# A change to a kernel

A Trainium2 kernel in raw Bass. Each change is traced through the code before it is run; then its result is given, and at the end why.

## The inputs

From the reference program:

~~~python
kernel_name = 'mk_hybrid_d1_jaxref_r8_b96e72'
~~~

The reference program's inputs, by name, type and shape:

~~~text
L0_attn_a_input_data: float32 [16, 256, 128]
L0_attn_a_qk: float32 [128, 128]
L0_attn_a_ov: float32 [128, 128]
L0_attn_b_ln1_g: float32 [128]
L0_attn_b_ln1_b: float32 [128]
L0_attn_b_w_in: float32 [128, 512]
L0_attn_b_w_conv: float32 [256, 4]
L0_attn_b_b_conv: float32 [256]
L0_attn_b_w_xproj: float32 [256, 96]
L0_attn_b_w_dt: float32 [64, 256]
L0_attn_b_b_dt: float32 [256]
L0_attn_b_A_log: float32 [256, 16]
L0_attn_b_Dp: float32 [256]
L0_attn_b_w_out: float32 [256, 128]
L0_attn_b_ln2_g: float32 [128]
L0_attn_b_ln2_b: float32 [128]
L0_attn_b_w_ff1: float32 [128, 512]
L0_attn_b_b_ff1: float32 [512]
L0_attn_b_w_ff2: float32 [512, 128]
L0_attn_b_b_ff2: float32 [128]
L0_ffn_Wg: float32 [128, 8]
L0_ffn_W1: float32 [8, 128, 256]
L0_ffn_W2: float32 [8, 256, 128]
~~~

## The kernel

This version passes the check below. Parts that the changes do not touch are left out, as marked.

~~~python
from contextlib import ExitStack
import concourse.bass as bass
from concourse import mybir
P = 128
ALU = mybir.AluOpType
ACT = mybir.ActivationFunctionType
AX = mybir.AxisListType.X
F32 = mybir.dt.float32
BF16 = mybir.dt.bfloat16
I32 = mybir.dt.int32
EPS = 1e-5
MASKED = -1e30
DIGITS = 15
class Chain:
    def __init__(self, eng, sem):
        self.eng, self.sem = eng, sem
        self.base, self.i, self.per, self.trips, self.k = 0, None, 0, 0, 0
    def loop(self, i, per, trips):
        self.base += self.k
        self.i, self.per, self.trips, self.k = i, per, trips, 0
    def end(self):
        assert self.k == self.per, (self.k, self.per)
        self.base += self.per * self.trips
        self.i, self.k = None, 0
    def step(self, ins):
        ins.then_inc(self.sem, 1)
        self.k += 1
    def wait(self):
        at = self.base + self.k
        self.eng.wait_ge(self.sem, at if self.i is None else self.i * self.per + at)
    def link(self, ins):
        self.step(ins)
        self.wait()
def hybrid_kernel(nc, x_in, qk, ov, ln1_g, ln1_b, w_in, w_conv, b_conv, w_xproj, w_dt, b_dt, A_log, Dp, w_out,
                  ln2_g, ln2_b, w_ff1, b_ff1, w_ff2, b_ff2, Wg, W1, W2, out, normed_rows, routed_out):
    B, S, D = x_in.shape
    T = B * S
    NT = T // P
    E = Wg.shape[1]
    F = W1.shape[2]
    FC = F // P
    CAP = max(1, T // E)
    RT = (T + E * (P - 1)) // P
    DI, TAPS = w_conv.shape
    NB = DI // P
    N = A_log.shape[1]
    R = w_dt.shape[0]
    FF = w_ff1.shape[1]
    FFC = FF // P
    G = 512
    NG = T // G
    GT = G // P
    GB = G // S
    PAD = TAPS - 1
    SP_ = S + PAD
    PR = R + 2 * N
    R8 = 8
    WIDE = 96
    LOW = 6
    assert NT * E == 256 and RT % 6 == 3 and FF == 2 * DI and TAPS == GT and S == 2 * P
    with ExitStack() as ctx:
        def sb(name, shape, dt=F32):
            return ctx.enter_context(nc.sbuf_tensor(name, shape, dt))
        def sem(name):
            return ctx.enter_context(nc.semaphore(name))
        bank = [ctx.enter_context(nc.psum_tensor(f"bank{k}", [P, 512], F32)) for k in range(4)]
        decay_ps = ctx.enter_context(nc.psum_tensor("decay_ps", [P, 2, NB, G], F32))
        bank += [decay_ps[:, s, b, :] for s in range(2) for b in range(NB)]
        bank = [b[:, :] for b in bank]
        X = sb("X", [P, NT, D])
# ... lines 71 to 78 left out
        XN = r_zs[:, 0, :].rearrange("p (j d) -> p j d", j=NT)
# ... lines 80 to 84 left out
        Y = r_zs[:, 1, :].rearrange("p (j d) -> p j d", j=NT)
        XA = r_delta[:, 0, :].rearrange("p (j d) -> p j d", j=NT)
# ... lines 87 to 96 left out
        work = sb("work", [P, max(6144, 2048 + B * SP_)])
        def carve(at, *shape):
            n = 1
            for k in shape:
                n *= k
            names = " ".join("abcd"[:len(shape)])
            v = work[:, at:at + n]
            if len(shape) > 1:
                v = v.rearrange(f"p ({names}) -> p {names}", **dict(zip("abcd", shape)))
            return v
        xn_a = carve(0, 2, 2, P)
        xT_a = carve(512, 2, S)
        uv_a = carve(1024, 2, 512)
        sc_a = carve(2048, 2, 384)
        pr_a = carve(2816, 2, 384)
        pT_a = carve(3584, 2, 384)
        xs = carve(0, 2, GT, P)
# ... lines 114 to 147 left out
        ident = sb("ident", [P, P])
# ... lines 149 to 184 left out
        rs, nmr, rs2, nmr2 = factor[:, 0], offset[:, 0], factor[:, 1], offset[:, 1]
# ... lines 186 to 198 left out
        B_T = sb("B_T", [P, NT, N])
# ... lines 200 to 224 left out
        s_x = [sem(f"s_x{q}") for q in range(4)]
# ... lines 226 to 231 left out
        a_xT = sem("a_xT")
# ... lines 233 to 236 left out
        a_exp = sem("a_exp")
        a_pT_ps = sem("a_pT_ps")
        a_pT = sem("a_pT")
        a_out_ps = sem("a_out_ps")
        a_fin = sem("a_fin")
# ... lines 242 to 244 left out
            def __init__(self, tag):
                self.xs = sem(f"{tag}_xs")
                self.ps = sem(f"{tag}_ps")
                self.xT = sem(f"{tag}_xT")
# ... lines 249 to 276 left out
        ffn = [Ffn(0), Ffn(1)]
# ... lines 278 to 322 left out
        def col(v, axis=1):
            return v.unsqueeze(axis)
        def over_tiles(v):
            return col(v, 2).broadcast_to([P, E, NT])
        def over_experts(v):
            return col(v, 1).broadcast_to([P, E, NT])
        def by_tile(v):
            return v.rearrange("p e j -> p j e")
        c_rows = routed_out[0:N * T // D, :].rearrange("(n a) d -> n (a d)", n=N)
        STEPS = NG * N
        def tokens_of(g):
            return slice(g * G, (g + 1) * G)
        def rows(routed, i):
            return routed[bass.ds(i * (3 * P), 3 * P), :].rearrange("(k p) d -> p k d", p=P)
        def slot(i, kind):
            return i % 2 * 2 * GT + kind * GT
        def apart(eng, semaphore, value):
            eng.wait_ge(semaphore, value)
            eng.sem_inc(s_passed, 1)
        block = ctx.enter_context(nc.Block())
        N_WEIGHTS = 18
        X1_BANK = (3, 1)
        SUM_LAG = 3
        DU_TURNS = (9, 11, 13, 15)
        OUT_BANK = 4
        HIDDEN_BANK = (2, 6, 7, 1)
        BEHIND = 3
        Y_LAG = 2
        Y_TURNS = (4, 6)
        GATES = (4, 6)
        FIRST = 1
        ATT_LOOP = (B - 4) // 2
        @block.sync
        def _(sp):
            for q in range(4):
                a, b = q * NT // 4, (q + 1) * NT // 4
                sp.dma_start(X[:, a:b, :], x_tiles[:, a:b, :]).then_inc(s_x[q], 16)
            sp.dma_start(qk_s[:, :], qk).then_inc(s_attn_w, 16)
            sp.dma_start(ov_s[:, :], ov).then_inc(s_attn_w, 16)
            def experts(n):
                sp.dma_start(W1s, W1.rearrange("e d f -> d e f")).then_inc(s_experts[n], 16)
                for c in range(FC):
                    sp.dma_start(W2s[:, :, c, :], W2[:, c * P:(c + 1) * P, :].rearrange("e p d -> p e d")).then_inc(
                        s_experts[n], 16)
            experts(0)
            def ld(dst, src):
                sp.dma_start(dst, src).then_inc(s_weights, 16)
# ... lines 370 to 386 left out
            def keep_normed(f):
                sp.wait_ge(f.turn.xs, NG)
                sp.dma_start(normed_rows.rearrange("(j p) d -> p j d", p=P), XN).then_inc(f.kept, 16)
            def routed_tiles(f):
                def store(i):
                    sp.wait_ge(f.y, i + 2)
                    sp.dma_start(rows(routed_out, i), ry).then_inc(f.stored, 16)
                sp.sem_inc(f.stored, 16)
                with sp.Fori(0, RT // 3) as i:
                    store(i)
# ... lines 397 to 416 left out
            for g in range(NG):
                a, b = g * GT, (g + 1) * GT
                sp.wait_ge(ffn[1].added, g + 1)
                sp.dma_start(out_tiles[:, a:b, :], X[:, a:b, :]).then_inc(s_out, 16)
            sp.wait_ge(s_out, 16 * NG)
        @block.gpsimd
        def _(pool):
            ch = Chain(pool, g_chain)
            def slot_tables():
                pool.iota(places, [[1, P], [0, R8]], base=0, channel_multiplier=0,
                          allow_small_or_imprecise_dtypes=True).then_inc(s_tables, 1)
                pool.iota(tiles_k, [[1, RT], [0, R8]], base=0, channel_multiplier=0,
                          allow_small_or_imprecise_dtypes=True).then_inc(s_tables, 1)
# ... lines 430 to 462 left out
            ch.step(pool.affine_select(out=blocks, in_=blocks, compare_op=ALU.is_ge, fill=0.0, base=0,
                                       pattern=[[-pairs, P // pairs], [0, pairs]], channel_multiplier=1))
            ch.wait()
            ch.step(pool.affine_select(out=blocks, in_=blocks, compare_op=ALU.is_ge, fill=0.0, base=pairs - 1,
                                       pattern=[[pairs, P // pairs], [0, pairs]], channel_multiplier=-1))
            ch.wait()
            pool.sem_inc(s_const, 1)
            def routed(f):
# ... lines 471 to 481 left out
                for j in range(NT):
                    pool.indirect_dma_start(out=Y[:, j, :], out_offset=None, in_=routed_out,
                                            in_offset=bass.IndirectOffsetOnAxis(ap=pos[:, j:j + 1],
                                                                                axis=0)).then_inc(
                                                f.gathered[j // GT], 16)
            routed(ffn[0])
            for m in range(STEPS):
                pool.wait_ge(c_h, m + 1)
# ... lines 490 to 494 left out
            slot_tables()
            routed(ffn[1])
        @block.scalar
        def _(act):
            ch = Chain(act, a_chain)
            A = nc.scalar.activation
            act.preload_act_table(ACT.Exp)
            def attend(n, c=0):
                s = (n + c) % 2 if isinstance(n, int) else c % 2
                def has(k):
                    return not isinstance(n, int) or 0 <= n + c + k < B
                if has(-1):
                    act.wait_ge(a_pT_ps, n + c)
                    A(pT_a[:, 1 - s], bank[7 - s][:, 0:384], ACT.Copy).then_inc(a_pT, 1)
                if has(0):
                    act.wait_ge(a_max, (n * 2) + (2 * c + 2))
                    A(pr_a[:, s, 0:P], sc_a[:, s, 0:P], ACT.Exp, scale=-1.0, bias=nmax[:, s, 0:1],
                      accum_out=psum_e[:, s, 0:1])
                    A(pr_a[:, s, P:P + S], sc_a[:, s, P:P + S], ACT.Exp, scale=-1.0, bias=nmax[:, s, 1:2],
                      accum_out=psum_e[:, s, 1:2]).then_inc(a_exp, 1)
                if has(1):
                    act.wait_ge(a_uv_ps, n + (c + 2))
                    A(uv_a[:, 1 - s, 0:S], bank[3 - s][:, 0:S], ACT.Copy).then_inc(a_uv, 1)
                    A(uv_a[:, 1 - s, S:2 * S], bank[3 - s][:, S:2 * S], ACT.Copy)
            for n in range(-1, FIRST):
                attend(n)
            with act.Fori(0, ATT_LOOP) as i:
                for c in range(2):
                    attend(i * 2, FIRST + c)
            for n in range(FIRST + 2 * ATT_LOOP, B + 1):
                attend(n)
            def kept_logits(f, g):
                act.wait_ge(f.logits, g + 1)
                A(logits_s[:, :, g * GT:(g + 1) * GT],
                  bank[7][:, 0:GT * WIDE].rearrange("p (q w) -> p w q", w=WIDE)[:, 0:E, :],
                  ACT.Copy).then_inc(f.logits_s, 1)
            def normed_tokens(f):
                for g in range(NG):
                    act.wait_ge(f.turn.ps, g + 1)
                    A(xsT[:, g % 2], bank[g % 4], ACT.Copy).then_inc(f.turn.xT, 1)
                    if g > 0:
                        kept_logits(f, g - 1)
                kept_logits(f, NG - 1)
            def route_ffn(f):
                act.wait_ge(f.shifted, 1)
                A(pe, pe, ACT.Exp).then_inc(f.exps, 1)
                act.wait_ge(f.hot_tile, 1)
                A(tile_ids[:, 0], hot_tile, ACT.Copy, scale=rows_p[:, 0:1]).then_inc(f.tile_ids, 1)
                act.preload_act_table(ACT.Gelu)
                def tiles(i):
                    for s in range(3):
                        act.wait_ge(f.h_ps, i * 3 + (s + 1))
                        A(rhT[:, s], bank[s][:, 0:F], ACT.Gelu).then_inc(f.h, 1)
                with act.Fori(0, RT // 3) as i:
                    tiles(i)
# ... lines 550 to 555 left out
            def second_block(g):
                act.wait_ge(m_conv, g + 1)
                A(xm[:, 1, g * G:(g + 1) * G], conv_sum[:, g % 2], ACT.Silu, bias=bconv_s[:, 1:2]).then_inc(m_x1, 1)
            def turned_group(g):
                act.wait_ge(m_turn.ps, g + 1)
                A(xaT[:, g * GB:(g + 1) * GB, PAD:SP_], bank[0].rearrange("p (q t) -> p q t", q=GB), ACT.Identity,
                  scale=g1[:, 0:1], bias=b1[:, 0:1]).then_inc(m_turn.xT, 1)
            def mixer_rows(g):
                act.wait_ge(m_factors, g + 1)
                if g > 1:
                    act.wait_ge(m_turn.ps, g - 1)
                for q in range(GT):
                    j = g * GT + q
                    last = A(xs[:, g % 2, q, :], X[:, j, :], ACT.Identity, scale=rs2[:, j:j + 1],
                             bias=nmr2[:, j:j + 1])
                last.then_inc(m_turn.xs, 1)
            act.wait_ge(s_prepared, 3 + NB)
            mixer_rows(0)
            turned_group(0)
            mixer_rows(1)
            for g in range(NG):
# ... lines 577 to 583 left out
                act.wait_ge(m_x1_ps, g + 1)
                A(conv_sum[:, g % 2], bank[X1_BANK[g % 2]], ACT.Copy, scale=wconv_s[:, PAD:TAPS]).then_inc(m_taps, 1)
                act.wait_ge(m_z_ps, g + 1)
                for b in range(NB):
# ... lines 588 to 596 left out
            with act.Fori(0, NG // 2) as i:
                ch.loop(i, 2 * (NB + 1), NG // 2)
                for s in range(2):
# ... lines 600 to 605 left out
                    last.then_inc(m_raw, 1)
                    ch.wait()
                    ch.link(A(ln_part[s], ln_part[s], ACT.Exp, scale=-1.0))
                    A(ln_part[s], ln_part[s], ACT.Ln, bias=one_c[:, 0:1]).then_inc(m_soft, 1)
# ... lines 610 to 612 left out
            def turned_du(g, k):
                act.wait_ge(c_uT_ps, g * GT + (k + 1))
                A(duT[:, g % 2, k], bank[3][:, 0:DI], ACT.Copy).then_inc(c_uT, 1)
            def turned_y(g):
                act.wait_ge(c_y, (g + 1) * N)
                if g > 0:
                    act.wait_ge(c_yd, NB * g)
                A(yT[g][:, 0:2], bank[0].rearrange("p (k d) -> p k d", k=2), ACT.Copy)
                A(yT[g][:, 2:4], bank[1].rearrange("p (k d) -> p k d", k=2), ACT.Copy).then_inc(c_yT, 1)
            def scaled(m):
                g, n = m // N, m % N
                if m > 1:
                    act.wait_ge(c_dBu, m - 1)
                if n == 0:
                    act.wait_ge(c_uT, (g + 1) * (GT - 1))
                for k in range(GT - 1):
                    last = A(dBuT[m % 2][:, k, :], duT[:, g % 2, k], ACT.Copy, scale=B_T[:, g * GT + k, n:n + 1])
                last.then_inc(c_scaled, 1)
# ... lines 631 to 653 left out
            def mixed_rows(g):
                act.wait_ge(d_factors, g + 1)
                for q in range(GT):
                    at = slot(g, 0) + q
                    last = A(xs_d[:, q, :], XA[:, g * GT + q, :], ACT.Identity, scale=rs2[:, at:at + 1],
                             bias=nmr2[:, at:at + 1])
                last.then_inc(d_turn.xs, 1)
            def mixed_turned(g):
                act.wait_ge(d_turn.ps, g + 1)
                A(xsT_d, bank[5], ACT.Identity, scale=g2[:, 0:1], bias=b2[:, 0:1]).then_inc(d_turn.xT, 1)
            def hidden(g):
                for c in range(FFC):
                    act.wait_ge(d_h_ps, g * FFC + (c + 1))
                    A(hT[:, c], bank[HIDDEN_BANK[c]], ACT.Gelu_apprx_tanh, bias=bff1_s[:, c:c + 1]).then_inc(d_h, 1)
            def tokens_turned(g):
                act.wait_ge(f.turn.ps, g + 1)
                A(xsT[:, 1], bank[OUT_BANK], ACT.Copy).then_inc(f.turn.xT, 1)
            def kept(g):
                act.wait_ge(f.logits, g + 1)
                A(logits_s[:, :, g * GT:(g + 1) * GT],
                  bank[3][:, 0:GT * WIDE].rearrange("p (q w) -> p w q", w=WIDE)[:, 0:E, :],
                  ACT.Copy).then_inc(f.logits_s, 1)
            mixed_rows(0)
            mixed_turned(0)
# ... lines 678 to 695 left out
        def _(dve):
            V = nc.vector
            ch = Chain(dve, v_chain)
            def norm_factors(at=slice(0, NT), n=NT, kinds=slice(0, 1)):
                st, k = stats[:, at, :], kinds.stop - kinds.start
                mean, var = mean2[:, at], var4[:, at]
                v, t, r, o = vv[:, 0:k, at], t32[:, 0:k, at], factor[:, kinds, at], offset[:, kinds, at]
                ch.step(V.tensor_tensor(mean, st[:, :, 1], st[:, :, 4], ALU.add))
                ch.step(V.tensor_tensor(var, st[:, :, 1], st[:, :, 4], ALU.subtract))
                ch.link(V.tensor_tensor(t[:, 0], st[:, :, 2], st[:, :, 5], ALU.add))
                ch.link(V.tensor_tensor(var, var, var, ALU.mult))
                ch.link(V.scalar_tensor_tensor(out=var, in0=t[:, 0], scalar=4.0 / D, in1=var, op0=ALU.mult,
                                               op1=ALU.add))
                if k == 2:
                    ch.step(V.tensor_scalar(v[:, 1], var, 0.25 * (1 + EPS), EPS * EPS, ALU.mult, ALU.add))
                ch.link(V.tensor_scalar(v[:, 0], var, 0.25, EPS, ALU.mult, ALU.add))
                ch.link(V.tensor_scalar(r.bitcast(I32), v.bitcast(I32), 1, None, ALU.logical_shift_right))
                ch.link(V.tensor_scalar(r.bitcast(I32), r.bitcast(I32), -1.0, float(0x5f3759df), ALU.mult, ALU.add))
                for _ in range(3):
                    ch.link(V.scalar_tensor_tensor(out=t, in0=r, scalar=-0.5, in1=r, op0=ALU.mult, op1=ALU.mult))
                    ch.link(V.tensor_tensor(t, t, v, ALU.mult))
                    ch.link(V.scalar_tensor_tensor(out=r, in0=t, scalar=1.5, in1=r, op0=ALU.add, op1=ALU.mult))
                ch.link(V.scalar_tensor_tensor(out=o, in0=col(mean).broadcast_to([P, k, n]), scalar=-0.5,
                                               in1=r, op0=ALU.mult, op1=ALU.mult))
            def one(tile, j):
                return tile[:, bass.ds(j, 1), :].rearrange("p a d -> p (a d)")
            def tile_stats(tile, j):
                return V.bn_stats(one(stats, j), one(tile, j))
            def normed(dst, src, j, r, m):
                return V.tensor_scalar(dst, one(src, j), r[:, bass.ds(j, 1)], m[:, bass.ds(j, 1)], ALU.mult, ALU.add)
            for j in range(NT):
                if j % (NT // 4) == 0:
                    dve.wait_ge(s_x[j * 4 // NT], 16)
                ch.step(tile_stats(X, j))
            ch.wait()
            norm_factors()
            dve.wait_ge(s_first_const, 1)
            def attend(n, c=0):
                s = (n + c) % 2 if isinstance(n, int) else c % 2
                r = 1 - s
                def has(k):
                    return not isinstance(n, int) or 0 <= n + c + k < B
                if has(0):
                    apart(dve, a_sc_ps, n + (c + 1))
                    V.tensor_tensor_reduce(sc_a[:, s, 0:P], bank[4 + s][:, 0:P], mask[:, P:S], -1.0 / D ** 0.5,
                                           3e38, ALU.add, ALU.min, nmax[:, s, 0:1]).then_inc(a_max, 1)
                    V.tensor_tensor_reduce(sc_a[:, s, P:P + S], bank[4 + s][:, P:P + S], mask[:, :], -1.0 / D ** 0.5,
                                           3e38, ALU.add, ALU.min, nmax[:, s, 1:2]).then_inc(a_max, 1)
                if has(2):
                    dve.wait_ge(a_xT_ps, n + (c + 3))
                    V.tensor_copy(xT_a[:, s], bank[s][:, 0:S]).then_inc(a_xT, 1)
                if has(3):
                    for k in range(2):
                        last = normed(xn_a[:, r, k, :], X, n * 2 + (2 * (c + 3) + k), rs, nmr)
                    last.then_inc(a_xn, 1)
                if has(-1):
                    dve.wait_ge(a_exp, n + c)
                    ch.link(V.reciprocal(rinv[:, r], psum_e[:, r]))
                    dve.wait_ge(a_out_ps, n + c)
                    for k in range(2):
                        xt = one(X, n * 2 + (2 * (c - 1) + k))
                        last = V.scalar_tensor_tensor(out=xt, in0=bank[4 + r][:, k * P:(k + 1) * P],
                                                      scalar=rinv[:, r, k:k + 1], in1=xt, op0=ALU.mult, op1=ALU.add)
                        if k == 0:
                            ch.step(last)
                    last.then_inc(a_fin, 1)
                    apart(dve, a_fin, n + (c + 2))
                    for k in range(2):
                        ch.step(tile_stats(X, n * 2 + (2 * (c - 1) + k)))
            for n in range(-3, FIRST):
                attend(n)
            with dve.Fori(0, ATT_LOOP) as i:
                ch.loop(i, 2 * 4, ATT_LOOP)
                for c in range(2):
                    attend(i * 2, FIRST + c)
            ch.end()
            for n in range(FIRST + 2 * ATT_LOOP, B + 1):
                attend(n)
            ch.wait()
            dve.wait_ge(s_const, 1)
            def normed_tokens(f):
                norm_factors()
                for g in range(NG):
                    for j in range(g * GT, (g + 1) * GT):
                        last = normed(XN[:, j, :], X, j, rs, nmr)
                    last.then_inc(f.turn.xs, 1)
            def route_ffn(f, n):
                logits = logits_s
                dve.wait_ge(f.logits_s, NG)
                ch.link(V.tensor_reduce(tl, by_tile(logits), AX, ALU.max))
                V.tensor_tensor(pe, logits, over_experts(tl), ALU.subtract).then_inc(f.shifted, 1)
                dve.wait_ge(f.exps, 1)
                ch.link(V.tensor_reduce(tl, by_tile(pe), AX, ALU.add))
                ch.link(V.reciprocal(tl, tl))
                V.tensor_tensor(prob, pe, over_experts(tl), ALU.mult).then_inc(f.to_turn, 1)
# ... lines 791 to 794 left out
                def three(v):
                    return v.broadcast_to([P, 3])
# ... lines 797 to 837 left out
                def totals_scan():
                    return V.tensor_tensor_scan(incl.rearrange("p e j -> p (e j)"),
                                                resets[:, :, :].rearrange("p e j -> p (e j)"), bank[1][:, 0:E * NT],
                                                0.0, ALU.mult, ALU.add)
# ... lines 842 to 877 left out
                def each(v):
                    return col(v.rearrange("p (q r) -> p q r", r=R8), 2).broadcast_to([P, *eights])
# ... lines 880 to 899 left out
                def turned_tiles(i):
                    three = dve.value_load(etab[0:1, bass.ds(i, 1)], min_val=0, max_val=E ** 3 - 1)
                    who = [three % E, three // E % E, three // (E * E)]
                    dve.wait_ge(f.x_ps, i + 1)
                    V.tensor_copy(rxT, bank[6][:, 0:3 * P].rearrange("p (s t) -> p s t", s=3))
                    for s in range(3):
                        last = V.tensor_copy(W1x[:, s:s + 1], W1s[:, bass.ds(who[s], 1), :])
                    last.then_inc(f.x, 1)
                def tiles(i, more):
                    if more:
                        turned_tiles(i + 1)
                    dve.wait_ge(f.stored, i * 16 + 16)
                    dve.wait_ge(f.y_ps, i + 1)
                    V.tensor_copy(ry, bank[7][:, 0:3 * P].rearrange("p (s d) -> p s d", s=3)).then_inc(f.y, 1)
# ... lines 914 to 916 left out
                with dve.Fori(0, RT // 3 - 1) as i:
                    tiles(i, True)
                tiles(RT // 3 - 1, False)
            def gathered_group(f, g):
                dve.wait_ge(f.gathered[g], 16 * GT)
                for j in range(g * GT, (g + 1) * GT):
                    ch.step(V.scalar_tensor_tensor(out=X[:, j, :], in0=Y[:, j, :], scalar=gate[:, j:j + 1],
                                                   in1=X[:, j, :], op0=ALU.mult, op1=ALU.add))
                ch.wait()
            normed_tokens(ffn[0])
            route_ffn(ffn[0], 0)
            dve.wait_ge(s_weights, 16 * (N_WEIGHTS - 1))
            dve.wait_ge(s_conv_ps, 1)
            V.tensor_tensor(wfold[:, :, 0:P], col(win_s[:, 0:P]).broadcast_to([P, TAPS, P]),
                            bank[6].rearrange("p (k c) -> p k c", k=TAPS), ALU.mult).then_inc(s_prepared, 1)
            for b in range(NB):
                V.tensor_scalar(diagD[:, b, :], ident[:, :], Dp_s[:, b:b + 1], None, ALU.mult).then_inc(
                    s_prepared, 1)
            ch.link(V.memset(xaT[:, :, 0:PAD], 0.0))
            dve.sem_inc(s_prepared, 1)
            ch.link(V.tensor_copy(bff2_hi, bff2_s))
            ch.step(V.tensor_scalar(bff2_parts[:, :], bff2_hi, ident[0:3, 0:1], None, ALU.mult))
            ch.link(V.tensor_tensor(bff2_rest, bff2_s, bff2_hi, ALU.subtract))
            ch.link(V.tensor_copy(bff2_mid, bff2_rest))
            ch.step(V.scalar_tensor_tensor(out=bff2_parts[:, :], in0=bff2_mid, scalar=ident[0:3, 1:2],
                                           in1=bff2_parts[:, :], op0=ALU.mult, op1=ALU.add))
            ch.link(V.tensor_tensor(bff2_low, bff2_rest, bff2_mid, ALU.subtract))
            V.scalar_tensor_tensor(out=bff2_parts[:, :], in0=bff2_low, scalar=ident[0:3, 2:3],
                                   in1=bff2_parts[:, :], op0=ALU.mult, op1=ALU.add).then_inc(s_prepared, 1)
            def joined(g):
                gathered_group(ffn[0], g)
                for j in range(g * GT, (g + 1) * GT):
                    ch.step(tile_stats(X, j))
                ch.wait()
            def factors(g, n):
                norm_factors(slice(g * GT, (g + n) * GT), n * GT, slice(0, 2))
                dve.sem_inc(m_factors, n)
            def later_taps(g):
                acc = conv_sum[:, g % 2].rearrange("p (q t) -> p q t", q=GB)
                x1 = bank[X1_BANK[g % 2]].rearrange("p (q t) -> p q t", q=GB)
                dve.wait_ge(m_taps, g + 1)
                for k in range(PAD - 1, -1, -1):
                    late = PAD - k
                    last = V.scalar_tensor_tensor(out=acc[:, :, late:S], in0=x1[:, :, 0:S - late],
                                                  scalar=wconv_s[:, k:k + 1], in1=acc[:, :, late:S], op0=ALU.mult,
                                                  op1=ALU.add)
                    if k:
                        ch.link(last)
                last.then_inc(m_conv, 1)
# ... lines 966 to 976 left out
            def projected(g):
                dve.wait_ge(m_dt_ps, g + 1)
                if g > 1:
                    dve.wait_ge(m_raw_ps, g - 1)
                    dve.wait_ge(m_bt_ps, g - 1)
                    dve.wait_ge(s_c_rows[g % 2], 16 * (g // 2))
                V.tensor_copy(proj[0:PR, g % 2], bank[g % 2][0:PR, :]).then_inc(m_dt, 1)
            def soft(g):
                at = tokens_of(g)
                dve.wait_ge(m_bt_ps, g + 1)
                V.tensor_copy(B_T[:, g * GT:(g + 1) * GT, :],
                              bank[2 + g % 2][:, 0:GT * PR].rearrange("p (q r) -> p q r", r=PR)[:, :, R:R + N]).then_inc(
                                  m_bt, 1)
                dve.wait_ge(m_soft, g + 1)
                V.tensor_tensor(delta[:, :, at], pos_part[g % 2], ln_part[g % 2], ALU.add).then_inc(m_delta, 1)
                dve.wait_ge(m_delta, g + 3)
                V.tensor_tensor(du[:, :, at], delta[:, :, at], xm[:, :, at], ALU.mult).then_inc(m_du, 1)
# ... lines 994 to 1001 left out
            def scaled_last(m):
                g, n = m // N, m % N
                if n == 0:
                    dve.wait_ge(c_uT_ps, (g + 1) * GT)
                V.tensor_scalar(dBuT[m % 2][:, GT - 1, :], bank[2][:, 0:DI],
                                B_T[:, g * GT + GT - 1, n:n + 1], None, ALU.mult).then_inc(c_scaled_last, 1)
            def scan(m):
                dve.wait_ge(c_dBu, m + 1)
                dve.wait_ge(c_decay, m + 1)
                if m > 3:
                    dve.wait_ge(c_y, m - 3)
                V.tensor_tensor_scan(h[:, m % 4].rearrange("p b t -> p (b t)"),
                                     decay[:, m % 2].rearrange("p b t -> p (b t)"),
                                     decay_ps[:, m % 2].rearrange("p b t -> p (b t)"), 0.0, ALU.mult,
                                     ALU.add).then_inc(c_h, 1)
            def gated(g, b):
                dve.wait_ge(c_yd, NB * g + (b + 1))
                V.tensor_tensor(xm[:, b, tokens_of(g)], bank[3], zs[:, b, tokens_of(g)], ALU.mult).then_inc(c_gated, 1)
# ... lines 1020 to 1031 left out
            def mixed(g):
                dve.wait_ge(p_out_ps, g + 1)
                for q in range(GT):
                    j = g * GT + q
                    ch.step(V.scalar_tensor_tensor(out=XA[:, j, :], in0=X[:, j, :], scalar=rs[:, j:j + 1],
                                                   in1=bank[OUT_BANK][:, q * P:(q + 1) * P], op0=ALU.mult,
                                                   op1=ALU.add))
                for q in range(GT):
                    j = g * GT + q
                    last = V.scalar_tensor_tensor(out=X[:, j, :], in0=X[:, j, :], scalar=gate[:, j:j + 1],
                                                  in1=bank[OUT_BANK][:, q * P:(q + 1) * P], op0=ALU.mult,
                                                  op1=ALU.add)
                last.then_inc(p_xa, 1)
                ch.wait()
                for q in range(GT):
                    ch.step(V.bn_stats(stats[:, slot(g, 0) + q, :], XA[:, g * GT + q, :]))
            def factors_of(i):
                a = slot(i, 0 if i < NG else 1)
                b = slot(i, 1 if i >= BEHIND else 0) + GT
                if 1 < i < NG + 2:
                    dve.wait_ge(d_turn.xs, i - 1)
                ch.wait()
                norm_factors(slice(a, b), b - a, slice(1, 2))
                dve.sem_inc(d_factors, 1)
            def finished(g):
                dve.wait_ge(d_y_ps, g + 1)
                dve.wait_ge(p_xa, g + 1)
                for q in range(GT):
                    j = g * GT + q
                    last = V.scalar_tensor_tensor(out=X[:, j, :], in0=X[:, j, :], scalar=nmr[:, j:j + 1],
                                                  in1=bank[0][:, q * P:(q + 1) * P], op0=ALU.add, op1=ALU.add)
                last.then_inc(d_x, 1)
                dve.wait_ge(d_x, g + 1)
                for q in range(GT):
                    ch.step(V.bn_stats(stats[:, slot(g + BEHIND, 1) + q, :], X[:, g * GT + q, :]))
            def token_rows(g):
                for q in range(GT):
                    at = slot(g + BEHIND, 1) + q
                    last = V.tensor_scalar(XN[:, g * GT + q, :], X[:, g * GT + q, :], rs2[:, at:at + 1],
                                           nmr2[:, at:at + 1], ALU.mult, ALU.add)
                last.then_inc(f.turn.xs, 1)
            mixed(0)
            factors_of(0)
            mixed(1)
            gated(NG - 1, 0)
            factors_of(1)
            mixed(2)
            factors_of(2)
            gated(NG - 1, 1)
            for g in range(1, NG + 1):
                finished(g - 1)
                if g + 2 < NG:
                    mixed(g + 2)
                factors_of(g + 2)
                token_rows(g - 1)
            route_ffn(ffn[1], 1)
            for g in range(NG):
                gathered_group(ffn[1], g)
                dve.sem_inc(ffn[1].added, 1)
        @block.tensor
        def _(pe_):
            mm, tr = nc.tensor.matmul, nc.tensor.transpose
            pe_.wait_ge(s_first_const, 1)
            pe_.wait_ge(s_attn_w, 32)
            pe_.sem_inc(a_fin, 2)
            def attend(n, c=0):
                s = (n + c) % 2 if isinstance(n, int) else c % 2
                r = 1 - s
                def has(k):
                    return not isinstance(n, int) or 0 <= n + c + k < B
                if has(-1):
                    pe_.wait_ge(a_exp, n + c)
                    for k in range(3):
                        last = tr(bank[6 + r][:, k * P:(k + 1) * P], pr_a[:, r, k * P:(k + 1) * P], ident[:, :])
                    last.then_inc(a_pT_ps, 1)
                if has(2):
                    pe_.wait_ge(a_xn, n + (c + 3))
                    for k in range(2):
                        last = tr(bank[s][:, k * P:(k + 1) * P], xn_a[:, s, k, :], ident[:, :])
                    last.then_inc(a_xT_ps, 1)
                if has(0):
                    pe_.wait_ge(a_uv, n + (c + 1))
                    pe_.wait_ge(a_fin, n + (c + 1))
                    mm(bank[4 + s][:, 0:P], uv_a[:, s, 0:P], xT_a[:, s, 0:P], start=True, stop=True)
                    mm(bank[4 + s][:, P:P + S], uv_a[:, s, P:S], xT_a[:, s, :], start=True,
                       stop=True).then_inc(a_sc_ps, 1)
                if has(-1):
                    pe_.wait_ge(a_pT, n + c)
                    v = [uv_a[:, r, S + k * P:S + (k + 1) * P] for k in range(2)]
                    mm(bank[4 + r][:, 0:P], pT_a[:, r, 0:P], v[0], start=True, stop=True)
                    mm(bank[4 + r][:, P:S], pT_a[:, r, P:2 * P], v[0], start=True, stop=False)
                    mm(bank[4 + r][:, P:S], pT_a[:, r, 2 * P:3 * P], v[1], start=False,
                       stop=True).then_inc(a_out_ps, 1)
                if has(1):
                    pe_.wait_ge(a_xT, n + (c + 2))
                    mm(bank[2 + r][:, 0:S], qk_s[:, :], xT_a[:, r], start=True, stop=True)
                    for k in range(2):
                        last = mm(bank[2 + r][:, S + k * P:S + (k + 1) * P], xT_a[:, r, k * P:(k + 1) * P],
                                  ov_s[:, :], start=True, stop=True)
                    last.then_inc(a_uv_ps, 1)
            for n in range(-2, FIRST):
                attend(n)
            with pe_.Fori(0, ATT_LOOP) as i:
                for c in range(2):
                    attend(i * 2, FIRST + c)
            for n in range(FIRST + 2 * ATT_LOOP, B + 1):
                attend(n)
            pe_.wait_ge(s_const, 1)
            pe_.wait_ge(s_weights, 16 * (N_WEIGHTS - 1))
            def logits_of(q, xT):
                return mm(bank[7][:, q * WIDE:(q + 1) * WIDE], xT, Wg_s[:, :], start=True, stop=True)
            def normed_tokens(f):
                def turned_group(g):
                    pe_.wait_ge(f.turn.xs, g + 1)
                    if g > 3:
                        pe_.wait_ge(f.turn.xT, g - 3)
                    for q in range(GT):
                        last = tr(bank[g % 4][:, q * P:(q + 1) * P], XN[:, g * GT + q, :], ident[:, :])
                    last.then_inc(f.turn.ps, 1)
                def logits(g):
                    pe_.wait_ge(f.turn.xT, g + 1)
                    if g > 0:
                        pe_.wait_ge(f.logits_s, g)
                    for q in range(GT):
                        last = logits_of(q, xsT[:, g % 2, q * P:(q + 1) * P])
                    last.then_inc(f.logits, 1)
                for g in range(NG):
                    turned_group(g)
                    if g > 0:
                        logits(g - 1)
                logits(NG - 1)
            def route_ffn(f, n):
# ... lines 1164 to 1172 left out
                pe_.wait_ge(f.to_turn, 2)
                tr(bank[4][:, 0:P], thr_row, ident[:, :]).then_inc(f.turned, 1)
                flags = flag_b[:, :, :].rearrange("p e j -> p (e j)")
                pe_.wait_ge(f.flags, DIGITS + 1)
                mm(bank[1][:, 0:E * NT], ones_b[:, :], flags, start=True, stop=True)
                mm(bank[0][:, 0:E * NT], not_before_b[:, :], flags, start=True, stop=False).then_inc(f.counts, 1)
                pe_.wait_ge(f.flags, DIGITS + 2)
                mm(bank[0][:, 0:E * NT], ones_b[:, :], over_tiles(cnt_b[:, :]), start=False, stop=True).then_inc(
                    f.counts, 1)
                pe_.wait_ge(f.flags, DIGITS + 3)
# ... lines 1183 to 1195 left out
                def turned_tiles(m, u):
                    pe_.wait_ge(f.loaded[u], m * 48 + 48)
                    for s in range(3):
                        last = tr(bank[6][:, s * P:(s + 1) * P], xin[:, u, s, :], ident[:, :])
                    last.then_inc(f.x_ps, 1)
# ... lines 1201 to 1232 left out
            pe_.wait_ge(s_prepared, 3 + NB)
            def turned_group(turn, g):
                pe_.wait_ge(turn.xs, g + 1)
                if g > 0:
                    pe_.wait_ge(turn.xT, g)
                for q in range(GT):
                    last = tr(bank[0][:, q * P:(q + 1) * P], xs[:, g % 2, q, :], ident[:, :])
                last.then_inc(turn.ps, 1)
            pe_.sem_inc(m_xc, 1)
            pe_.sem_inc(m_z, 1)
# ... lines 1243 to 1266 left out
            def project(g):
                pe_.wait_ge(m_x1, g + 1)
                if g > 1:
                    pe_.wait_ge(m_dt, g - 1)
                for b in range(NB):
                    last = mm(bank[g % 2][0:PR, :], wx_s[:, b, :], xm[:, b, tokens_of(g)], start=(b == 0),
                              stop=(b == NB - 1))
                last.then_inc(m_dt_ps, 1)
            def to_raw(g):
                pe_.wait_ge(m_z, NG + 1)
                pe_.wait_ge(m_dt, g + 1)
                pe_.wait_ge(m_raw, g + 1)
                for b in range(NB):
                    last = mm(bank[4 + g % 2 * 2 + b], wdt_s[:, b * P:(b + 1) * P], proj[0:R, g % 2], start=True,
                              stop=True)
                last.then_inc(m_raw_ps, 1)
            def turned_bc(g):
                if g > 1:
                    pe_.wait_ge(m_bt, g - 1)
                for k in range(GT):
                    last = tr(bank[2 + g % 2][:, k * PR:(k + 1) * PR], proj[0:PR, g % 2, k * P:(k + 1) * P],
                              ident[0:PR, 0:PR])
                last.then_inc(m_bt_ps, 1)
# ... lines 1290 to 1297 left out
            def turned_du(g, k):
                pe_.wait_ge(m_du, g + 1)
                if k == GT - 1:
                    pe_.wait_ge(c_scaled_last, g * N)
                elif k > 0:
                    pe_.wait_ge(c_uT, g * (GT - 1) + k)
                elif g > 1:
                    pe_.wait_ge(c_gated, NB * (g - 1))
                for b in range(NB):
                    last = tr(bank[2 if k == GT - 1 else 3][:, b * P:(b + 1) * P],
                              du[:, b, g * G + k * P:g * G + (k + 1) * P], ident[:, :])
                last.then_inc(c_uT_ps, 1)
            def turned_dBu(m):
                pe_.wait_ge(c_scaled, m + 1)
                pe_.wait_ge(c_scaled_last, m + 1)
                if m > 1:
                    pe_.wait_ge(c_h, m - 1)
                for k in range(GT):
                    for b in range(NB):
                        last = tr(decay_ps[:, m % 2, b, k * P:(k + 1) * P], dBuT[m % 2][:, k, b * P:(b + 1) * P],
                                  ident[:, :])
                last.then_inc(c_dBu, 1)
            def summed(m):
                g, n = m // N, m % N
                pe_.wait_ge(c_hC, m + 1)
                if n == 0 and g > 0:
                    pe_.wait_ge(c_yT, g)
                for k in range(GT):
                    for b in range(NB):
                        at = k % 2 * DI + b * P
                        last = mm(bank[k // 2][:, at:at + P], h[:, m % 4, b, k * P:(k + 1) * P], ident[:, :],
                                  start=(n == 0 and at == 0), stop=(n == N - 1), is_transpose=True,
                                  skip_group_check=True)
                last.then_inc(c_y, 1)
            def y_of(g, b):
                pe_.wait_ge(c_yT, g + 1)
                if b == 0:
                    pe_.wait_ge(c_uT, (GT - 1) * min(g + 2, NG))
                else:
                    pe_.wait_ge(c_gated, NB * g + b)
                mm(bank[3], diagD[:, b, :], xm[:, b, tokens_of(g)], start=True, stop=False, skip_group_check=True)
                for k in range(GT):
                    last = mm(bank[3][:, k * P:(k + 1) * P], yT[g][:, k, b * P:(b + 1) * P], ident[:, :], start=False,
                              stop=True, is_transpose=True, skip_group_check=True)
                last.then_inc(c_yd, 1)
            def out_proj(g):
# ... lines 1344 to 1348 left out
                if g > BEHIND + 1:
                    pe_.wait_ge(ffn[1].turn.xT, g - (BEHIND + 1))
                for q in range(GT):
                    j = g * GT + q
# ... lines 1353 to 1370 left out
            def mixed_turned(g):
                pe_.wait_ge(d_turn.xs, g + 1)
                for q in range(GT):
                    last = tr(bank[5][:, q * P:(q + 1) * P], xs_d[:, q, :], ident[:, :])
                last.then_inc(d_turn.ps, 1)
            def hidden(g):
                pe_.wait_ge(d_turn.xT, g + 1)
                for c in range(FFC):
                    mm(bank[HIDDEN_BANK[c]], wff1_s[:, c * P:(c + 1) * P], xsT_d, start=True,
                       stop=True).then_inc(d_h_ps, 1)
            def dense_out(g):
                pe_.wait_ge(d_x, g)
                mm(bank[0], ones_b[0:3, :], col(bff2_parts[:, :]).broadcast_to([3, GT, D]), start=True, stop=False,
                   skip_group_check=True)
                for q in range(GT):
                    for c in range(FFC):
                        if q == 0:
                            pe_.wait_ge(d_h, g * FFC + (c + 1))
                        last = mm(bank[0][:, q * P:(q + 1) * P], hT[:, c, q * P:(q + 1) * P], wff2_s[:, c, :],
                                  start=False, stop=(c == FFC - 1), skip_group_check=True)
                last.then_inc(d_y_ps, 1)
            def tokens_turned(g):
                pe_.wait_ge(ffn[1].turn.xs, g + 1)
                pe_.wait_ge(p_xa, min(g + 5, NG))
                if g > 0:
                    pe_.wait_ge(ffn[1].turn.xT, g)
                for q in range(GT):
                    last = tr(bank[OUT_BANK][:, q * P:(q + 1) * P], XN[:, g * GT + q, :], ident[:, :])
                last.then_inc(ffn[1].turn.ps, 1)
            def logits(g):
                pe_.wait_ge(ffn[1].turn.xT, g + 1)
                if g > 0:
                    pe_.wait_ge(ffn[1].logits_s, g)
                for q in range(GT):
                    last = mm(bank[3][:, q * WIDE:(q + 1) * WIDE], xsT[:, 1, q * P:(q + 1) * P], Wg_s[:, :],
                              start=True, stop=True)
                last.then_inc(ffn[1].logits, 1)
            y_of(NG - 1, 0)
            mixed_turned(0)
# ... lines 1410 to 1433 left out
_INS = ["L0_attn_a_input_data", "L0_attn_a_qk", "L0_attn_a_ov", "L0_attn_b_ln1_g", "L0_attn_b_ln1_b",
# ... lines 1435 to 1438 left out
def kernel(**inputs):
# ... lines 1440 to 1445 left out
    for name in _INS:
        a = _np.ascontiguousarray(inputs[name])
        arrays[f"in_{name}"] = a
        args.append(nc.dram_tensor(f"in_{name}", a.shape, _mybir.dt.from_np(a.dtype), kind="ExternalInput").ap())
# ... lines 1450 to 1452 left out
    args.append(nc.dram_tensor("out_0", shape, _mybir.dt.float32, kind="ExternalOutput").ap())
    for name, n in (("normed_rows", tokens), ("routed_out", rows)):
        args.append(nc.dram_tensor(name, (n, shape[2]), _mybir.dt.float32, kind="Internal").ap())
# ... lines 1456 to 1459 left out
~~~

## The check

Each version is built for the chip and then run in the instruction-level simulator with its race detector on. The run must end, and the outputs must be finite and agree with the reference within bounds. A version can fail by a data race, a semaphore race, a deadlock, NaN or inf, wrong values, a read of memory that it has not written, or a refusal by the build. The simulator fills memory that was never written with NaN and refuses most reads of bytes that still belong to an earlier tile. The race detector takes semaphore waits and drains, with what follows from them, as order. Queue order serves between TensorE's matmuls and transposes, except in the row-tile case below; on another engine it does not order a compute instruction's write after an earlier compute instruction's read, whatever the distance. It also counts as data races, when nothing orders them, two engines on one PSUM bank and 32-partition quadrant, reads included; two matmuls from different row tiles of one tiling mode into one bank and quadrant; and two Pool instructions in which different Q7 cores both read or both write the same 16 partitions, the cores being counted from each operand's start partition. A wait on an engine's compute instruction covers its earlier compute instructions. Most reads of SBUF or PSUM bytes last written under another tensor's name are refused, padding included.

## Change 1, to the kernel above

~~~diff
--- before.py
+++ after.py
@@ -505,7 +505,7 @@
                     return not isinstance(n, int) or 0 <= n + c + k < B
                 if has(-1):
                     act.wait_ge(a_pT_ps, n + c)
-                    A(pT_a[:, 1 - s], bank[7 - s][:, 0:384], ACT.Copy).then_inc(a_pT, 1)
+                    A(pT_a[:, 1 - s], bank[1][:, 0:384], ACT.Copy).then_inc(a_pT, 1)
                 if has(0):
                     act.wait_ge(a_max, (n * 2) + (2 * c + 2))
                     A(pr_a[:, s, 0:P], sc_a[:, s, 0:P], ACT.Exp, scale=-1.0, bias=nmax[:, s, 0:1],
@@ -515,6 +515,8 @@
                 if has(1):
                     act.wait_ge(a_uv_ps, n + (c + 2))
                     A(uv_a[:, 1 - s, 0:S], bank[3 - s][:, 0:S], ACT.Copy).then_inc(a_uv, 1)
+                    if has(-1):
+                        act.wait_ge(a_out_ps, n + c)
                     A(uv_a[:, 1 - s, S:2 * S], bank[3 - s][:, S:2 * S], ACT.Copy)
             for n in range(-1, FIRST):
                 attend(n)
@@ -723,12 +725,13 @@
                 return V.bn_stats(one(stats, j), one(tile, j))
             def normed(dst, src, j, r, m):
                 return V.tensor_scalar(dst, one(src, j), r[:, bass.ds(j, 1)], m[:, bass.ds(j, 1)], ALU.mult, ALU.add)
-            for j in range(NT):
-                if j % (NT // 4) == 0:
-                    dve.wait_ge(s_x[j * 4 // NT], 16)
-                ch.step(tile_stats(X, j))
+            def quarter_stats(q):
+                dve.wait_ge(s_x[q], 16)
+                for j in range(q * NT // 4, (q + 1) * NT // 4):
+                    ch.step(tile_stats(X, j))
+            quarter_stats(0)
             ch.wait()
-            norm_factors()
+            norm_factors(slice(0, NT // 4), NT // 4)
             dve.wait_ge(s_first_const, 1)
             def attend(n, c=0):
                 s = (n + c) % 2 if isinstance(n, int) else c % 2
@@ -743,7 +746,7 @@
                                            3e38, ALU.add, ALU.min, nmax[:, s, 1:2]).then_inc(a_max, 1)
                 if has(2):
                     dve.wait_ge(a_xT_ps, n + (c + 3))
-                    V.tensor_copy(xT_a[:, s], bank[s][:, 0:S]).then_inc(a_xT, 1)
+                    V.tensor_copy(xT_a[:, s], bank[0][:, 0:S]).then_inc(a_xT, 1)
                 if has(3):
                     for k in range(2):
                         last = normed(xn_a[:, r, k, :], X, n * 2 + (2 * (c + 3) + k), rs, nmr)
@@ -754,7 +757,7 @@
                     dve.wait_ge(a_out_ps, n + c)
                     for k in range(2):
                         xt = one(X, n * 2 + (2 * (c - 1) + k))
-                        last = V.scalar_tensor_tensor(out=xt, in0=bank[4 + r][:, k * P:(k + 1) * P],
+                        last = V.scalar_tensor_tensor(out=xt, in0=bank[6 + r][:, k * P:(k + 1) * P],
                                                       scalar=rinv[:, r, k:k + 1], in1=xt, op0=ALU.mult, op1=ALU.add)
                         if k == 0:
                             ch.step(last)
@@ -764,21 +767,32 @@
                         ch.step(tile_stats(X, n * 2 + (2 * (c - 1) + k)))
             for n in range(-3, FIRST):
                 attend(n)
+                if n < 0:
+                    quarter_stats(n + 4)
+            ch.wait()
+            norm_factors(slice(NT // 4, NT), NT * 3 // 4)
             with dve.Fori(0, ATT_LOOP) as i:
                 ch.loop(i, 2 * 4, ATT_LOOP)
                 for c in range(2):
                     attend(i * 2, FIRST + c)
             ch.end()
-            for n in range(FIRST + 2 * ATT_LOOP, B + 1):
+            for n in range(FIRST + 2 * ATT_LOOP, B):
                 attend(n)
             ch.wait()
+            def token_rows(f, g):
+                for j in range(g * GT, (g + 1) * GT):
+                    last = normed(XN[:, j, :], X, j, rs, nmr)
+                last.then_inc(f.turn.xs, 1)
+            norm_factors(slice(0, NT - GT), NT - GT)
+            token_rows(ffn[0], 0)
+            attend(B)
             dve.wait_ge(s_const, 1)
-            def normed_tokens(f):
-                norm_factors()
-                for g in range(NG):
-                    for j in range(g * GT, (g + 1) * GT):
-                        last = normed(XN[:, j, :], X, j, rs, nmr)
-                    last.then_inc(f.turn.xs, 1)
+            def later_tokens(f):
+                for g in range(1, NG):
+                    token_rows(f, g)
+                    if g == NG - 3:
+                        ch.wait()
+                        norm_factors(slice(NT - GT, NT), GT)
             def route_ffn(f, n):
                 logits = logits_s
                 dve.wait_ge(f.logits_s, NG)
@@ -923,7 +937,7 @@
                     ch.step(V.scalar_tensor_tensor(out=X[:, j, :], in0=Y[:, j, :], scalar=gate[:, j:j + 1],
                                                    in1=X[:, j, :], op0=ALU.mult, op1=ALU.add))
                 ch.wait()
-            normed_tokens(ffn[0])
+            later_tokens(ffn[0])
             route_ffn(ffn[0], 0)
             dve.wait_ge(s_weights, 16 * (N_WEIGHTS - 1))
             dve.wait_ge(s_conv_ps, 1)
@@ -1064,7 +1078,7 @@
                 dve.wait_ge(d_x, g + 1)
                 for q in range(GT):
                     ch.step(V.bn_stats(stats[:, slot(g + BEHIND, 1) + q, :], X[:, g * GT + q, :]))
-            def token_rows(g):
+            def last_rows(g):
                 for q in range(GT):
                     at = slot(g + BEHIND, 1) + q
                     last = V.tensor_scalar(XN[:, g * GT + q, :], X[:, g * GT + q, :], rs2[:, at:at + 1],
@@ -1083,7 +1097,7 @@
                 if g + 2 < NG:
                     mixed(g + 2)
                 factors_of(g + 2)
-                token_rows(g - 1)
+                last_rows(g - 1)
             route_ffn(ffn[1], 1)
             for g in range(NG):
                 gathered_group(ffn[1], g)
@@ -1099,29 +1113,23 @@
                 r = 1 - s
                 def has(k):
                     return not isinstance(n, int) or 0 <= n + c + k < B
-                if has(-1):
-                    pe_.wait_ge(a_exp, n + c)
-                    for k in range(3):
-                        last = tr(bank[6 + r][:, k * P:(k + 1) * P], pr_a[:, r, k * P:(k + 1) * P], ident[:, :])
-                    last.then_inc(a_pT_ps, 1)
                 if has(2):
                     pe_.wait_ge(a_xn, n + (c + 3))
+                    if has(1):
+                        pe_.wait_ge(a_xT, n + (c + 2))
                     for k in range(2):
-                        last = tr(bank[s][:, k * P:(k + 1) * P], xn_a[:, s, k, :], ident[:, :])
+                        last = tr(bank[0][:, k * P:(k + 1) * P], xn_a[:, s, k, :], ident[:, :])
                     last.then_inc(a_xT_ps, 1)
                 if has(0):
                     pe_.wait_ge(a_uv, n + (c + 1))
-                    pe_.wait_ge(a_fin, n + (c + 1))
                     mm(bank[4 + s][:, 0:P], uv_a[:, s, 0:P], xT_a[:, s, 0:P], start=True, stop=True)
                     mm(bank[4 + s][:, P:P + S], uv_a[:, s, P:S], xT_a[:, s, :], start=True,
                        stop=True).then_inc(a_sc_ps, 1)
                 if has(-1):
-                    pe_.wait_ge(a_pT, n + c)
-                    v = [uv_a[:, r, S + k * P:S + (k + 1) * P] for k in range(2)]
-                    mm(bank[4 + r][:, 0:P], pT_a[:, r, 0:P], v[0], start=True, stop=True)
-                    mm(bank[4 + r][:, P:S], pT_a[:, r, P:2 * P], v[0], start=True, stop=False)
-                    mm(bank[4 + r][:, P:S], pT_a[:, r, 2 * P:3 * P], v[1], start=False,
-                       stop=True).then_inc(a_out_ps, 1)
+                    pe_.wait_ge(a_exp, n + c)
+                    for k in range(3):
+                        last = tr(bank[1][:, k * P:(k + 1) * P], pr_a[:, r, k * P:(k + 1) * P], ident[:, :])
+                    last.then_inc(a_pT_ps, 1)
                 if has(1):
                     pe_.wait_ge(a_xT, n + (c + 2))
                     mm(bank[2 + r][:, 0:S], qk_s[:, :], xT_a[:, r], start=True, stop=True)
@@ -1129,6 +1137,14 @@
                         last = mm(bank[2 + r][:, S + k * P:S + (k + 1) * P], xT_a[:, r, k * P:(k + 1) * P],
                                   ov_s[:, :], start=True, stop=True)
                     last.then_inc(a_uv_ps, 1)
+                if has(-1):
+                    pe_.wait_ge(a_pT, n + c)
+                    pe_.wait_ge(a_fin, n + c)
+                    v = [uv_a[:, r, S + k * P:S + (k + 1) * P] for k in range(2)]
+                    mm(bank[6 + r][:, 0:P], pT_a[:, r, 0:P], v[0], start=True, stop=True)
+                    mm(bank[6 + r][:, P:S], pT_a[:, r, P:2 * P], v[0], start=True, stop=False)
+                    mm(bank[6 + r][:, P:S], pT_a[:, r, 2 * P:3 * P], v[1], start=False,
+                       stop=True).then_inc(a_out_ps, 1)
             for n in range(-2, FIRST):
                 attend(n)
             with pe_.Fori(0, ATT_LOOP) as i:
~~~

### Trace

1. The diff in order.
   - ACT: the probability copy reads `bank[1]`; `act.wait_ge(a_out_ps, n + c)` precedes the second `uv_a` copy.
   - DVE: statistics by quarter on `s_x[q]`, with `norm_factors` split at NT/4.
   - DVE: the xT copy reads `bank[0]`; the output is read from `bank[6 + r]`.
   - DVE: three more `quarter_stats`, the second `norm_factors`, `attend(B)` split off, and `token_rows(ffn[0], 0)` before it. `later_tokens` replaces `normed_tokens`, and the old `token_rows` is renamed `last_rows`.
   - PE: x transposes to bank 0 with an `a_xT` wait; the `a_fin` wait leaves the scores; probability transposes go to bank 1 after the scores; the output matmuls move last, into `bank[6 + r]`, with `a_fin >= n + c`.

2. Trip numbers. S=256 gives NT=2B and NG=NT/4. B=16 serves as an example consistent with the asserts: NT=32, NG=8, ATT_LOOP=6. The loop covers n=1..12 and the tail 13..16. Batch b owns tiles 2b and 2b+1.

3. Quarter statistics. The first `norm_factors` covers tiles 0..7. DVE n=-3,-2,-1,0 normalise batches 0..3, which are tiles 0..7. `quarter_stats(n + 4)` gives q=1,2,3 at n=-3,-2,-1, each behind its own `s_x[q]`. Then `ch.wait()` and factors 8..31 come before n=1 reads tile 8. Output updates of X start at n=1, after those statistics were read. All slices of `mean2`, `var4`, `vv`, `t32`, `factor` and `offset` are disjoint, and the last link closes each. `ch` gains steps only outside the loop; `loop` folds them into the base, and each attend in the loop still makes 4 steps, so 8 per trip agrees with `2 * 4`.

4. Can bank 0 be overwritten before DVE copies it? PE at n writes batch n+2 and waits `a_xT >= n+2`, which is the copy of batch n+1. At n=-2 there is no predecessor; at n=-1 the value is 1; at n=13 it is 15. The bank alternates cleanly between PE and DVE.

5. Bank 1. PE at n writes probabilities of batch n-1. The previous reader is the ACT copy of batch n-2. PE waited for it at n-1 with `a_pT >= n-1`, now before the output matmuls. For n=2 that is `a_pT >= 1`. ACT reads bank 1 only after `a_pT_ps >= n`. The bank also holds no x transposes any more.

6. Scores without `a_fin`: does PE overwrite `bank[4 + s]` while DVE reduces batch n-2? PE at n-1 waited `a_exp >= n-1`. That Exp of batch n-2 waited `a_max >= 2(n-2)+2`, so both reductions have finished. At n=15 it is `a_exp >= 14`, behind `a_max >= 28`. This holds even in the tail, where the `a_xn` wait disappears. The output no longer uses this bank, so the removed wait protects nothing else.

7. Output banks 6 and 7. Batch n-1 goes to `bank[6 + r]`, last read for batch n-3. PE's own `sem_inc(a_fin, 2)` plus batches 0..n-3 makes n, matching `a_fin >= n`. At n=3 it needs 3, which is batch 0 finished. DVE cannot increment `a_fin` before PE's initial 2, since it first waits `a_out_ps`; no rival increment can meet a wait. DVE's own wait of n+2 for batch n-1 is still exact. Accumulation: both regions start with `start=True`, and only P:S is accumulated, directly after its own start, so cleared bits elsewhere in the bank do no harm.

8. `uv_a`. The output matmul for batch n-1 now follows `a_uv_ps` for batch n+1, and both share slot r. Could ACT overwrite the V half too early? The added `a_out_ps >= n` precedes exactly that copy. The first half, columns 0:S, was read by scores n-1, earlier on PE than the `a_uv_ps` increment. For n=-1 and 0 no earlier batch occupies the slot.

9. The second copy has no increment. Before PE rewrites `bank[2 + r]` with batch n+1, ACT must have finished the V copy of batch n-1, issued in ACT n-2. PE at n waits `a_exp >= n`, an instruction in ACT n-1 and so later; a wait on an engine's compute instruction covers its earlier compute instructions. At n=1 that is `a_exp >= 1`, after ACT n=-1. The V read in PE n is likewise covered by `a_pT >= n`.

10. Remaining SBUF slots. DVE writes `xT_a[:, s]` for n+2 after `a_sc_ps >= n+1`, beyond both readers of batch n. `xn_a[:, r]` follows `a_xT_ps >= n+3`. `pr_a[:, s]` follows `a_pT_ps >= n`, which covers the transposes of n-2. `pT_a` slot reuse follows the same wait, because PE's output matmul of n-3 precedes those transposes. `psum_e` reuse follows `a_max` of trip n, after the reciprocal in DVE n-1.

11. Does the order deadlock? In trip n, PE transposes x on n-1 products and makes the scores on `a_uv >= n+1` from ACT n-1. It then transposes probabilities on ACT n-1's exp, and makes uv on `a_xT >= n+2` from DVE n-1. ACT n copies pT without needing anything later, which frees PE's output matmul; `a_out_ps` then frees ACT's second copy. ACT's Exp needs only DVE n's reductions, which need the scores. DVE then needs `a_out_ps >= n`, whose inputs are available. No edge returns.

12. Tail. After DVE n=15, statistics exist for tiles 0..29. `ch.wait()` precedes factors 0..27, and `token_rows(ffn[0], 0)` reads tiles 0..3. The old readers of `rs` were normed rows, covered through the transposes and `ch.wait()`. `attend(B)` then finishes tiles 30 and 31. In `later_tokens`, g=5 triggers the factors for 28..31, and g=7 consumes them; g=6 uses 24..27. `turn.xs` receives 1+7=8=NG.

13. `turn.xs` now reaches 1 before `attend(B)` reads bank 7. Can PE write bank 7? `turned_group(0)` writes bank 0, last read at DVE n=13. `logits(0)` writes bank 7, but comes after `turned_group(1)`, which waits `turn.xs >= 2`; that increment follows `attend(B)` on DVE. Bank 1 was last read by the ACT copy that PE awaited with `a_pT >= 16`. Banks 2 and 3 were last read before exp 16.

14. Early ACT write of `xsT`: its address is in left-out lines. Even if it shared `work`, PE's last `pT_a` and `uv_a` reads precede `turned_group(0)`, and DVE's last `sc_a` write precedes the first `turn.xs`. `attend(B)` on DVE touches only small tiles, X and PSUM.

15. `token_rows(ffn[0], 0)` also precedes `dve.wait_ge(s_const, 1)`. Its operands are X, `rs`, `nmr` and XN, none written by the printed Pool lines. Whether left-out Pool setup uses the storage of `r_zs` cannot be seen. PE still waits `s_const` before it transposes. The rename to `last_rows` matches its only printed call, and slice shapes fit those `factors` already uses.

16. Weighing up: no fault is found. The riskiest new access is the logits write to bank 7 near the last output read, closed by `pe_.wait_ge(f.turn.xs, g + 1)` at g=1. Next is the V-half overwrite, closed by the added `a_out_ps` wait. What remains is the unseen storage beneath XN. The forecast is a pass.

Verdict before the run: it passes the check (chance of passing: 85 in 100).

### Result

The version passed the check.

## Why change 1 passed

A near version failed with a data race:

~~~text
RaceCondition: Single-core race (core 0)
WRITE(work) without proper synchronization with prior op READ(work) which is PE instruction #26, but this WRITE is only synchronized with PE instructions through #24.
Prior Instruction I-5765 :  PE Matmult out=[dt.float32@decay_ps_set+1152:[[2048, 128], [1, 128]]] in=[dt.float32@work_set+1280:[[6192, 128], [1, 128]], dt.float32@work_set+3712:[[6192, 128], [1, 128]]] start_tensor_calc=True stop_tensor_calc=False tile_size=(128, 128) tile_position=(0, 0) 
Current Instruction I-1328 : ACT Activation out=[dt.float32@work_set+1280:[[6192, 128], [1, 256]]] in=[dt.float32@bank2_set+256:[[512, 128], [1, 256]], 0, 1, 0] func=ActivationFunctionType.Copy 
~~~

From that version to this one:

~~~diff
--- before.py
+++ after.py
@@ -516,4 +516,6 @@
                     act.wait_ge(a_uv_ps, n + (c + 2))
                     A(uv_a[:, 1 - s, 0:S], bank[3 - s][:, 0:S], ACT.Copy).then_inc(a_uv, 1)
+                    if has(-1):
+                        act.wait_ge(a_out_ps, n + c)
                     A(uv_a[:, 1 - s, S:2 * S], bank[3 - s][:, S:2 * S], ACT.Copy)
             for n in range(-1, FIRST):
~~~

The new order in PE's `attend` puts the output matmuls of batch n-1 after `last.then_inc(a_uv_ps, 1)`. ACT's wait `a_uv_ps, n + (c + 2)` therefore no longer implies that PE has read the V half of the same `uv_a` slot. Batches n-1 and n+1 share slot r. The added `act.wait_ge(a_out_ps, n + c)` stands directly before the copy into `uv_a[:, 1 - s, S:2 * S]`. The increment sits on the last output matmul, so it covers all three reads of `v`.

The near version lacks only those two lines. Its message gives an ACT write at work+1280, which is 1024 + 256, slot 0's V half. The prior PE read takes work+1280 and work+3712 (3584 + 128, `pT_a` slot 0, P:2P) and writes decay_ps+1152, which is bank 6 at column P. That is the second output matmul, with start true and stop false. The write is ordered only through PE #24, likely the last uv matmul, while the read is #26.

In the starting kernel the output matmuls came before the uv matmuls, so `a_uv_ps` covered them. The rule is in the check and the message: a wait on an engine's compute instruction covers its earlier compute instructions, not later ones.

On a chip. No chip run of this version is shown, and a pass in the simulator leaves that open.

The trace in hindsight. The forecast was right. Step 8 decided it: it asked whether ACT could overwrite the V half too early and closed that with the added `a_out_ps >= n`, the line whose absence gave the near version's race. Step 9 covered the copy that carries no increment, step 11 the possible cycle from the new wait, and step 13 the early `turn.xs`; recounted with B=16, their values hold.

Step 2's B=16 is the first dimension of `L0_attn_a_input_data` in the list of inputs. Steps 14 and 15 rested on left-out lines, the addresses of `xsT` and the storage of `r_zs`; the pass settles both doubts for the simulator.

To carry over. When an engine's matmuls are moved behind the increment that a writer of their operand waits on, check each half of the reused buffer separately: the half they read needs a wait that covers the moved matmuls, such as one on their own semaphore.
